# A change to a kernel

A Trainium2 kernel in raw Bass. Each change is traced through the code before it is run; then its result is given, and at the end why.

## The inputs

The reference program's inputs, by name, type and shape:

~~~text
x: float32 [64, 64, 128]
ctx_1024: float32 [64, 64, 128]
mask_BxS2_fk1: float32 [64, 64]
mask_BxS2_ik0: int32 [64, 64]
L0_xattn_Wq: float32 [128, 1024]
L0_xattn_Wk: float32 [128, 1024]
L0_xattn_Wv: float32 [128, 1024]
L0_xattn_Wo: float32 [1024, 128]
L0_ffn_rW1: float32 [128, 512]
L0_ffn_rb1: float32 [512]
L0_ffn_rW2: float32 [512, 512]
L0_ffn_rb2: float32 [512]
L0_ffn_rW3: float32 [512, 8]
L0_ffn_rb3: float32 [8]
L0_ffn_eW1: float32 [8, 128, 512]
L0_ffn_eb1: float32 [8, 512]
L0_ffn_eW2: float32 [8, 512, 128]
L0_ffn_eb2: float32 [8, 128]
L1_xattn_q_w: float32 [128, 128]
L1_xattn_q_b: float32 [128]
L1_xattn_k_w: float32 [128, 128]
L1_xattn_k_b: float32 [128]
L1_xattn_v_w: float32 [128, 128]
L1_xattn_v_b: float32 [128]
L1_ffn_kernel: bfloat16 [128, 128]
L1_ffn_input_scale: float32 [1]
L1_ffn_kernel_scale: float32 [1]
L1_ffn_bias: bfloat16 [128]
L2_xattn_Wq: float32 [128, 128]
L2_xattn_bq: float32 [128]
L2_xattn_Wk: float32 [128, 128]
L2_xattn_bk: float32 [128]
L2_xattn_Wv: float32 [128, 128]
L2_xattn_bv: float32 [128]
L2_xattn_Wo: float32 [128, 128]
L2_xattn_bo: float32 [128]
L2_ffn_router_w: float32 [8, 128]
L2_ffn_w1: float32 [8, 512, 128]
L2_ffn_b1: float32 [8, 512]
L2_ffn_w2: float32 [8, 128, 512]
L2_ffn_b2: float32 [8, 128]
L3_xattn_q_w: float32 [128, 128]
L3_xattn_q_b: float32 [128]
L3_xattn_k_w: float32 [128, 128]
L3_xattn_k_b: float32 [128]
L3_xattn_v_w: float32 [128, 128]
L3_xattn_v_b: float32 [128]
L3_xattn_o_w: float32 [128, 128]
L3_xattn_o_b: float32 [128]
L3_ffn_router_w: float32 [8, 128]
L3_ffn_experts_bias: float32 [8]
L3_ffn_w1: float32 [8, 128, 256]
L3_ffn_w3: float32 [8, 128, 256]
L3_ffn_w2: float32 [8, 256, 128]
L3_ffn_sw1: float32 [1, 128, 256]
L3_ffn_sw3: float32 [1, 128, 256]
L3_ffn_sw2: float32 [1, 256, 128]
~~~

## The kernel

This version passes the check below. Parts that the changes do not touch are left out, as marked.

~~~python
import itertools
from contextlib import ExitStack
import numpy as np
import concourse.bass as bass
from concourse import mybir
F32 = mybir.dt.float32
F32R = mybir.dt.float32r
BF16 = mybir.dt.bfloat16
U32 = mybir.dt.uint32
I32 = mybir.dt.int32
ALU = mybir.AluOpType
ACT = mybir.ActivationFunctionType
AX = mybir.AxisListType.X
P = 128
SEQ = 64
# ... lines 16 to 18 left out
HEADS = 16
PAIRS = HEADS // 2
# ... lines 21 to 73 left out
    def inside(self, n):
        return self.i is not None or 0 <= self.off < n
# ... lines 76 to 90 left out
class Core:
    def __init__(self, nc, stack, args):
        self.nc, self.stack, self.args = nc, stack, args
        self.banks = stack.enter_context(nc.psum_tensor("banks", [P, 8 * 512], F32))
        self.bank = [self.banks[:, 512 * n:512 * n + 512] for n in range(8)]
# ... lines 96 to 107 left out
    def sb(self, name, shape, dt=F32, stack=None):
        return (stack or self.stack).enter_context(self.nc.sbuf_tensor(name, shape, dt))
    def sem(self, name):
        return self.stack.enter_context(self.nc.semaphore(name))
# ... lines 112 to 128 left out
NEWTON_STEPS = 3
# ... lines 130 to 170 left out
def some_links(links, count):
    for _ in itertools.islice(links, count):
        pass
def norm_scale(core, dve, tiles):
    some_links(norm_links(core, dve, tiles), NORM_LINKS)
def normalize(core, u, out, rstd, sem, k=1, c=0):
    at = u.at(k, c)
    one = slice(at, at + 1) if isinstance(at, int) else bass.ds(at, 1)
    ins = core.nc.vector.tensor_scalar(out, tile_of(core.x, u, k, c), core.mean[:, one], rstd[:, one],
                                       ALU.subtract, ALU.mult)
    if sem is not None:
        ins.then_inc(sem, 1)
def allocate(core, names, stack=None):
    for group in names:
        core.groups[group] = GROUPS[group]
        core.loaded[group] = core.sem("loaded_" + group)
        core.loads[group] = DMA_INC * len(GROUPS[group])
# ... lines 188 to 216 left out
        ins = core.nc.vector.bn_stats(core.stats[:, t], core.x[:, t])
# ... lines 218 to 220 left out
def wide_attention(core, later):
# ... lines 222 to 227 left out
    with ExitStack() as stack:
        sb = lambda name, shape, dt=F32: core.sb("wide_" + name, shape, dt, stack)
# ... lines 230 to 243 left out
        probs = [sb("probs0", [P, PAIRS, 2, SEQ])[:], sb("probs1", [P, PAIRS, 2, SEQ])[:], w["wide_wk"][:].rearrange("p (f h k) -> p f h k", f=PAIRS, h=2)]
        top = sb("top", [P, 2, PAIRS])
# ... lines 246 to 255 left out
        scored, topped, shifted, exped, masked = sem("scored"), sem("topped"), sem("shifted"), sem("exped"), sem("masked")
# ... lines 257 to 262 left out
        s_bank, p_bank, o_bank = core.bank[0:2], core.bank[2:4], core.bank[6:8]
# ... lines 264 to 270 left out
        inside = lambda j: 0 <= j < TILES
# ... lines 272 to 274 left out
        with nc.Block() as block:
# ... lines 276 to 311 left out
            def _(pool):
                for s in range(TILES + LAG):
# ... lines 314 to 326 left out
                    if starts_group(s):
# ... lines 328 to 330 left out
                        nc.gpsimd.tensor_tensor(ctx_low[g % SLOTS][:, TOK:], ctx[g % SLOTS][:, 0:SEQ], ctx_high[g % SLOTS][:, TOK:],
                                                ALU.subtract).then_inc(ctx_low_ready, 1)
                    if s == TILES:
                        pool.wait_ge(router_high, 1)
                        nc.gpsimd.tensor_tensor(core.rw1_low[:], w["moe0_rw1"][:], core.rw1_high[:], ALU.subtract).then_inc(router_low, 1)
                    if s == TILES + LAG - 1:
                        pool.wait_ge(router_high, 2)
                        nc.gpsimd.tensor_tensor(core.rw2_low[:], w["moe0_rw2"][:], core.rw2_high[:], ALU.subtract).then_inc(router_low, 1)
                    if s == 2:
                        pool.wait_ge(split_high, 3)
                        nc.gpsimd.tensor_tensor(wv_low[:], w["wide_wv"][:], wv_high[:], ALU.subtract).then_inc(values_split, 1)
            @block.vector
            def _(dve):
# ... lines 344 to 355 left out
                nc.vector.tensor_tensor(wq_low[:], w["wide_wq"][:], wq_high[:], ALU.subtract).then_inc(split_low, 1)
# ... lines 357 to 359 left out
                def between(step, place):
                    if step == 1 and place == 1:
                        first_stats(core, dve, 1)
                        dve.wait_ge(core.first_stats, 2)
                        some_links(to_half, 4)
                    if step == 2:
                        some_links(to_half, 5 if place == 0 else 3 if place == 4 else 0)
                    if step == 3 and place == 1:
                        some_links(to_half, NORM_LINKS)
# ... lines 369 to 375 left out
                    if 12 <= step < 15:
                        if step == 12 and place == 1:
                            dve.wait_ge(core.first_stats, 3)
                        some_links(to_end, 2 if place else 0)
                        if step == 14 and place == 1:
                            some_links(to_end, NORM_LINKS)
# ... lines 382 to 388 left out
                    if 23 <= step < 27:
                        if step == 23 and place == 1:
                            dve.wait_ge(group_stats, HALF_TILES // GROUP)
                        some_links(for_next, 1 if place else 0)
                for s in range(TILES + LAG):
                    p, b, c, e, d = stages(s)
                    between(s, 0)
                    if starts_group(p):
                        dve.wait_ge(high_taken, p // GROUP + 1)
                        nc.vector.tensor_tensor(x_low[:], t_bank[:], x_high[:], ALU.subtract).then_inc(low_taken, 1)
                    if p == 0:
                        dve.wait_ge(split_high, 2)
                        nc.vector.tensor_tensor(wk_low[:], w["wide_wk"][:], wk_high[:], ALU.subtract).then_inc(split_low, 1)
                    between(s, 1)
                    if inside(b):
                        dve.wait_ge(scored, b + 1)
                        for h2 in range(2):
                            nc.vector.tensor_reduce(top[:, h2], by_pair(s_bank[h2]), AX, ALU.max).then_inc(topped, 1)
                        if b >= KEPT:
                            dve.wait_ge(pt_made, 2 * (b - KEPT) + 2)
                        for h2 in range(2):
                            dve.wait_ge(topped, 2 * b + 1 + h2)
                            nc.vector.tensor_tensor(probs[b % KEPT][:, :, h2], by_pair(s_bank[h2]),
                                                    top[:, h2].unsqueeze(2).to_broadcast([P, PAIRS, SEQ]), ALU.subtract
                                                    ).then_inc(shifted, 1)
                    between(s, 2)
                    if inside(c):
                        dve.wait_ge(masked, 2 * c + 2)
                        by_head = probs[c % KEPT].rearrange("p f h k -> p (f h) k")
                        nc.vector.tensor_reduce(total[:].rearrange("p f h -> p (f h)"), by_head, AX, ALU.add).then_inc(summed, 1)
# ... lines 419 to 427 left out
                    if s == TILES + 3:
                        arrived(core, dve, "moe0")
                        for t in range(UNIT):
                            ins = nc.vector.tensor_scalar(core.xhat[:, t], core.x[:, t], core.mean[:, t:t + 1], core.rstd[:, t:t + 1],
                                                          ALU.subtract, ALU.mult)
# ... lines 433 to 435 left out
                    if s == TILES + LAG - 1:
                        dve.wait_ge(next_high, 1)
                        nc.vector.tensor_tensor(core.x_low[:], t_bank[:], core.x_high[:], ALU.subtract).then_inc(low_taken, 1)
# ... lines 439 to 452 left out
                some_links(for_next, NORM_LINKS)
            @block.scalar
            def _(act):
# ... lines 456 to 458 left out
                for s in range(TILES + LAG):
# ... lines 460 to 501 left out
                    if inside(b):
                        for h2 in range(2):
                            act.wait_ge(shifted, 2 * b + 1 + h2)
                            nc.scalar.activation(probs[b % KEPT][:, :, h2], probs[b % KEPT][:, :, h2], ACT.Exp, scale=scale
# ... lines 506 to 525 left out
            def _(pe):
# ... lines 527 to 534 left out
                def turn(e, n):
                    for k in range(4):
                        ins = nc.tensor.transpose(t_bank[:, k * P:(k + 1) * P],
                                                  probs[e % KEPT][:, 4 * n + k].rearrange("p h k -> p (h k)"), w["ident"][:])
# ... lines 539 to 557 left out
                for s in range(TILES + LAG):
                    p, b, c, e, d = stages(s)
                    if inside(b):
                        pe.wait_ge(q_taken, 2 * b + 2)
                        pe.wait_ge(k_taken, 2 * b + 2)
                        if b >= 1:
                            pe.wait_ge(shifted, 2 * b)
                        pe.sem_inc(settled, 1)
                        rows, keys = q_t[b % 2], k_t[b % 2]
                        for t in range(GROUP):
                            for f in range(2):
                                for h2 in range(2):
                                    for n in range(2):
                                        m, at = 2 * t + f, t * P + SEQ * n
                                        ins = nc.tensor.matmul(s_bank[h2 ^ n][half(n), m * SEQ:(m + 1) * SEQ],
                                                               rows[half(h2), f, at:at + SEQ], keys[half(h2), f, at:at + SEQ],
                                                               start=True, stop=True)
                        ins.then_inc(scored, 1)
# ... lines 576 to 656 left out
DUOS = TILES // 2
# ... lines 658 to 661 left out
def narrow_attention(core, name, over_keys, masked_keys, later=(), early=True):
# ... lines 663 to 670 left out
    with ExitStack() as stack:
        sb = lambda n, shape, dt=F32: core.sb(f"{name}_{n}", shape, dt, stack)
# ... lines 673 to 680 left out
        top = sb("top", [P, 4, 8])
        probs = [sb(f"probs{n}", [P, 2, HEADS, SEQ]) for n in range(2)]
# ... lines 683 to 710 left out
        scored, topped, shifted, exped = sem("scored"), sem("topped"), sem("shifted"), sem("exped")
# ... lines 712 to 717 left out
        s_bank = core.bank[0:4]
# ... lines 719 to 726 left out
        with nc.Block() as block:
# ... lines 728 to 745 left out
            def _(pool):
# ... lines 747 to 767 left out
                def spread_columns(u):
                    if masked_keys:
                        if u.past(2):
                            pool.wait_ge(scored, u.at(1, -1))
                        nc.gpsimd.tensor_copy(mask_stage[u.parity][:], duo_of(w["minus_huge"], u)).then_inc(mask_staged, 1)
                    pool.wait_ge(qk_taken, u.at(2, 2))
                    if u.past(1):
                        pool.wait_ge(scored, u.at(1, 0))
# ... lines 776 to 779 left out
                def add_halves(u):
                    for t in range(2):
# ... lines 782 to 784 left out
                        part = probs[u.parity][:, t]
# ... lines 786 to 819 left out
            def _(dve):
# ... lines 821 to 841 left out
                def between(step, place):
                    if 2 <= step < 7:
                        some_links(to_end, 2 if place else 1)
                    if step == 7 and place == 0:
                        some_links(to_end, NORM_LINKS)
                        shifts(SECOND_HALF)
                    if LAG + 8 <= step < LAG + 13:
                        if step == LAG + 8 and place == 0:
                            dve.wait_ge(duo_stats_made, DUOS // 2)
                        some_links(for_next, 2 if place else 1)
                    if over_keys and 3 <= step < 3 + PREPARE_LINKS and place == 1:
                        some_links(prepare, 1)
# ... lines 854 to 856 left out
                def tops(u):
                    dve.wait_ge(scored, u.at(1, 1))
                    nc.vector.tensor_reduce(top[:].rearrange("p j n -> p (j n)"), core.banks[:, 0:4 * 512].rearrange("p (n k) -> p n k", k=SEQ),
                                            AX, ALU.max, negate=not over_keys).then_inc(topped, 1)
# ... lines 861 to 866 left out
                def sums(c):
                    for t in range(2):
                        dve.wait_ge(halved, c.at(2, 1 + t))
                        nc.vector.tensor_reduce(total[:, t * HEADS:(t + 1) * HEADS], halves[:, t], AX, ALU.add
# ... lines 871 to 875 left out
                def shift_down(b):
                    if b.past(2):
                        dve.wait_ge(pt_made, b.at(4, -4))
                    dve.wait_ge(topped, b.at(1, 1))
                    for t in range(2):
                        scored_part = core.banks[:, 0:4 * 512].rearrange("p (j t g k) -> p t j g k", j=4, t=2, k=SEQ)[:, t]
                        ins = nc.vector.tensor_tensor(
                            probs[b.parity][:, t].rearrange("p (j g) k -> p j g k", j=4), scored_part,
                            top[:].rearrange("p j (t g) -> p t j g", t=2)[:, t].unsqueeze(3).to_broadcast([P, 4, 4, SEQ]),
                            ALU.subtract).then_inc(shifted, 1)
# ... lines 886 to 892 left out
                def body(s):
                    f, a, c, b, p = stages(s)
                    between(s.off, 0)
                    if not over_keys:
                        if f.inside(DUOS):
                            take_outputs(f)
                        if b.inside(DUOS):
                            tops(b)
# ... lines 901 to 919 left out
                    if b.inside(DUOS):
                        tops(b)
# ... lines 922 to 924 left out
                    if b.inside(DUOS):
                        shift_down(b)
# ... lines 927 to 932 left out
                some_links(for_next, NORM_LINKS)
                if over_keys:
                    some_links(prepare, PREPARE_LINKS)
            @block.scalar
            def _(act):
                arrived(core, act, name)
                act.wait_ge(norm_ready, 1)
                def body(s):
# ... lines 941 to 963 left out
                    if p.inside(DUOS):
                        act.wait_ge(projected, p.at(1, 1))
                        if p.past(2):
                            act.wait_ge(scored, p.at(1, -1))
# ... lines 968 to 975 left out
                    if b.inside(DUOS) and not over_keys:
# ... lines 977 to 979 left out
                        for n in range(2):
                            nc.scalar.activation(
                                probs[b.parity][:, :, 8 * n:8 * n + 8].rearrange("p t (j g) k -> p j t (g k)", j=2),
                                core.banks[:, 1024 * n:1024 * n + 1024].rearrange("p (j t k) -> p j t k", j=2, t=2),
# ... lines 984 to 995 left out
                    if b.inside(DUOS):
# ... lines 997 to 1008 left out
                        for t in range(2 if over_keys else 0):
                            act.wait_ge(shifted, b.at(2, 1 + t))
                            part = probs[b.parity][:, t].rearrange("p h k -> p (h k)")
# ... lines 1012 to 1014 left out
            def _(pe):
# ... lines 1016 to 1019 left out
                keep_warm(core, s_bank[3], 10)
# ... lines 1021 to 1024 left out
                def scores(u):
                    pe.wait_ge(spread, u.at(1, 1))
                    if u.past(1):
                        pe.wait_ge(shifted if over_keys else exped, u.at(2, 0))
# ... lines 1029 to 1031 left out
                    for t in range(2):
                        out = lambda j, b: s_bank[j][half(b), t * 256:t * 256 + 256]
# ... lines 1034 to 1044 left out
                    ins.then_inc(scored, 1)
                def turn_top(u):
                    pe.wait_ge(topped, u.at(1, 1))
                    for j in range(4):
                        ins = nc.tensor.matmul(top_bank[32 * j:32 * j + 32, 0:P], top[:].rearrange("p j n -> p (j n)"), w["ident"][:],
                                               start=True, stop=True)
                    ins.then_inc(top_turned, 1)
                def lower(u):
                    pe.wait_ge(top_taken, u.at(1, 1))
                    for b in range(2):
                        for j in range(4):
                            r = slice(32 * j, 32 * j + 32)
                            ins = nc.tensor.matmul(s_bank[j][half(b), :], top_t[r, half(b)], w["row_pick"][r, :],
# ... lines 1058 to 1073 left out
                def probs_back(u, t):
                    pe.wait_ge(exped, u.at(2, 1 + t))
                    for n in range(2):
# ... lines 1077 to 1080 left out
                        for g in range(4):
                            f = 4 * n + g
                            ins = nc.tensor.transpose(pt_bank[n][:, g * P:g * P + P],
                                                      probs[u.parity][:, t, 2 * f:2 * f + 2].rearrange("p h k -> p (h k)"),
# ... lines 1085 to 1145 left out
                def attend_over_queries(u):
# ... lines 1147 to 1149 left out
                    for t in range(2):
                        for g in range(2):
                            for j in range(4):
                                f = 4 * g + j
                                ins = nc.tensor.matmul(
                                    h_bank[32 * j:32 * j + 32, (2 * t + g) * P:(2 * t + g + 1) * P],
                                    v_bd[u.parity][:, t, f].rearrange("p b h d -> p (b h d)"),
                                    probs[u.parity][:, t, 2 * f:2 * f + 2].rearrange("p h l -> p (h l)"), start=True, stop=True)
                    ins.then_inc(headed, 1)
                def body(s):
# ... lines 1160 to 1180 left out
                    if s.i is None and s.off == 1:
                        keep_warm(core, s_bank[3], 4)
# ... lines 1183 to 1204 left out
def prepare_product(core, dve, parts, done):
# ... lines 1206 to 1230 left out
    link(nc.vector.tensor_tensor(rounded, rounded, power, ALU.subtract))
# ... lines 1232 to 1240 left out
def fp8_product(core):
    nc, w = core.nc, core.w
    with ExitStack() as stack:
        sb = lambda n, shape, dt=F32: core.sb("fp8_" + n, shape, dt, stack)
# ... lines 1245 to 1253 left out
        shifted = sem("shifted")
# ... lines 1255 to 1261 left out
        with nc.Block() as block:
            @block.vector
            def _(dve):
                def shifts(tiles):
                    nc.vector.scalar_tensor_tensor(shift[:, tiles], core.mean[:, tiles], -1.0, core.rstd[:, tiles],
                                                   ALU.mult, ALU.mult).then_inc(shifted, 1)
# ... lines 1268 to 1270 left out
                def between(u):
                    if u < 2:
                        some_links(to_end, 2)
                    if u == UNITS - 1:
                        some_links(for_next, 2)
                def round_unit(u):
# ... lines 1277 to 1289 left out
                    nc.vector.tensor_tensor(r, r, power[:], ALU.subtract).then_inc(rounding, 1)
# ... lines 1291 to 1303 left out
                for s in range(UNITS + 3):
# ... lines 1305 to 1308 left out
                    if s == 1:
                        some_links(to_end, NORM_LINKS)
                        shifts(SECOND_HALF)
                    if s == UNITS:
                        some_links(for_next, 4)
# ... lines 1314 to 1317 left out
                    if s == UNITS:
                        some_links(for_next, NORM_LINKS)
# ... lines 1320 to 1332 left out
            def _(act):
                act.wait_ge(shifted, 1)
                def normalise_unit(u):
                    if u == UNITS // 2:
                        act.wait_ge(shifted, 2)
# ... lines 1338 to 1409 left out
def sparse_experts(core, name, out=None):
# ... lines 1411 to 1421 left out
    with ExitStack() as stack:
        sb = lambda n, shape, dt=F32: core.sb(f"{name}_{n}", shape, dt, stack)
# ... lines 1424 to 1435 left out
        before = sb("before", [P, 2, (TILES + 1) * EXPERTS], BF16)
# ... lines 1437 to 1491 left out
        with nc.Block() as block:
# ... lines 1493 to 1515 left out
            def _(dve):
                arrived(core, dve, name, "route")
                to_end = norm_links(core, dve, SECOND_HALF)
                for u in range(UNITS):
                    if u == UNITS // 2:
                        some_links(to_end, NORM_LINKS)
# ... lines 1522 to 1524 left out
                    for t in range(UNIT):
                        at = u * UNIT + t
                        ins = nc.vector.tensor_scalar(xhat[u % 4][:, t], core.x[:, at], core.mean[:, at:at + 1],
                                                      core.rstd[:, at:at + 1], ALU.subtract, ALU.mult)
                        if u < UNITS // 2:
                            some_links(to_end, 1)
# ... lines 1531 to 1548 left out
                for k in range(2):
                    if k == 1:
                        link(nc.vector.scalar_tensor_tensor(logits[:], one_hot[:, 0], MASKED, logits[:], ALU.mult, ALU.add))
                    link(nc.vector.tensor_reduce(best[:, k], logits[:], AX, ALU.max))
                    link(nc.vector.tensor_tensor(match[:], logits[:], wide(best[:, k]), ALU.is_equal))
                    link(nc.vector.tensor_tensor(match[:], match[:], per_expert(w["route_reverse"][:]), ALU.mult))
                    link(nc.vector.tensor_reduce(first[:], match[:], AX, ALU.max))
                    link(nc.vector.tensor_tensor(one_hot[:, k], match[:], wide(first[:]), ALU.is_equal))
                nc.vector.tensor_tensor(apart[:], best[:, 1], best[:, 0], ALU.subtract).then_inc(leaned, 1)
# ... lines 1558 to 1570 left out
                link(nc.vector.tensor_reduce(ends[:], sums[:], AX, ALU.add))
                link(nc.vector.tensor_tensor(starts[:], ends[:], blocks_of[:], ALU.subtract))
# ... lines 1573 to 1576 left out
                link(nc.vector.tensor_reduce(pos[:].rearrange("p (k t) -> p k t", k=2), placed[:], AX, ALU.add))
# ... lines 1578 to 1602 left out
                link(nc.vector.tensor_reduce(expert_f[:], passed[:], AX, ALU.add))
# ... lines 1604 to 1774 left out
        sb = lambda n, shape, dt=F32: core.sb("moe3_" + n, shape, dt, stack)
# ... lines 1776 to 1806 left out
                core.rows, bass.IndirectOffsetOnAxis(ap=self.slot[:, k, at:at + 1], axis=0), self.xhat[:, at], None
            ).then_inc(self.sent[t], DMA_INC)
SHARED_FIRST = 26
# ... lines 1810 to 1818 stand in the diff
    hd = D // HEADS
    scale = hd ** -0.5
    flat = "p t c -> p (t c)"
# ... lines 1822 to 1829 left out
    part_of = lambda duo: [n for n, part in enumerate(BACK_PARTS) if duo in part][0]
    with ExitStack() as stack:
        sb = lambda n, shape, dt=F32: core.sb(f"{name}_{n}", shape, dt, stack)
# ... lines 1833 to 1838 left out
        shift = sb("shift", [P, TILES])
        xhat = [sb(f"xhat{n}", [P, 2, P]) for n in range(2)]
        x_t = sb("x_t", [P, 2 * P])
        row_t = [sb(f"row_t{n}", [P, 2, P]) for n in range(2)]
        col_bd = [until_back[:, 6144 + 1024 * n:7168 + 1024 * n].rearrange("p (g c) -> p g c", g=4) for n in range(2)]
        group_bias = sb("group_bias", [P, 4])
        top = sb("top", [P, 4, 8])
        probs = [until_back[:, 2048 * n:2048 * n + 2048].rearrange("p (t h k) -> p t h k", t=2, k=SEQ) for n in range(2)]
        inverse = sb("inverse", [P, 2 * HEADS])
        based = [sb(f"based{n}", [P, 2, P]) for n in range(2)]
        constant = sb("constant", [P, P])
        probs_t = [until_back[:, 4096 + 1024 * n:5120 + 1024 * n].rearrange("p (f q) -> p f q", q=P) for n in range(2)]
        v_bd = [sb(f"v_bd{n}", [P, 2, 2, PAIRS, 2, hd + 1]) for n in range(2)]
# ... lines 1852 to 1857 left out
        scored, topped, shifted = sem("scored"), sem("topped"), sem("shifted")
# ... lines 1859 to 1869 left out
        s_bank, pt_bank, p_bank, h_bank = core.bank[0:4], core.bank[4:6], core.bank[6], core.bank[7]
# ... lines 1871 to 1875 left out
        inside = lambda u: 0 <= u < DUOS
# ... lines 1877 to 1908 left out
        with nc.Block() as block:
# ... lines 1910 to 1937 left out
            def _(pool):
                def bring_back(duo):
                    for t in range(2 * duo, 2 * duo + 2):
                        for k in range(2):
# ... lines 1942 to 1948 stand in the diff
                for h2 in range(2):
                    pool.wait_ge(zeroed, 2 * h2 + 2)
# ... lines 1951 to 1954 left out
                nc.gpsimd.memset(d.xhat[:, :, P:ROW], 0.0).then_inc(filled, 1)
                arrived(core, pool, "const", "dispatch")
# ... lines 1957 to 1963 stand in the diff
                for s in range(STEPS_ALL):
                    c = s - 3
                    if inside(c):
# ... lines 1967 to 1971 left out
                        if BACK_AHEAD + c < DUOS:
                            bring_back(BACK_AHEAD + c)
# ... lines 1974 to 1989 left out
            def _(dve):
# ... lines 1991 to 1999 left out
                def norm_part(g, part):
# ... lines 2001 to 2005 left out
                    if part == 0:
                        dve.wait_ge(duo_stats_made, 2 * g + 2)
                        nc.vector.tensor_tensor(mean, even, odd, ALU.add)
                        nc.vector.tensor_tensor(apart, even, odd, ALU.subtract)
# ... lines 2010 to 2032 left out
                NORM_PARTS = 7 + 3 * NEWTON_STEPS
                def norm_parts(g, first, last):
                    if g in range(QUADS):
                        for part in range(first, last):
                            norm_part(g, part)
                def choose_part(g, part):
# ... lines 2039 to 2042 left out
                    if part == 0 or part == 6:
# ... lines 2044 to 2047 left out
                        mark(nc.vector.tensor_reduce(d.best[:, k], logits[:], AX, ALU.max))
# ... lines 2049 to 2052 left out
                    elif part in (3, 9):
                        mark(nc.vector.tensor_reduce(d.first[:], d.match[:], AX, ALU.max))
# ... lines 2055 to 2058 left out
                    else:
                        nc.vector.tensor_tensor(d.apart[:, QUAD * g:QUAD * g + QUAD], d.best[:, 1], d.best[:, 0], ALU.subtract)
# ... lines 2061 to 2063 left out
                CHOOSE_PARTS = 12
                def choose_parts(g, first, last):
                    if g in range(QUADS):
                        for part in range(first, last):
                            choose_part(g, part)
# ... lines 2069 to 2076 left out
                def tally(g):
                    dve.wait_ge(chosen_made, g + 1)
                    settled()
                    mark(nc.vector.tensor_reduce(d.tally[:], d.chosen[g % 2][:].rearrange("p t e -> p e t"), AX, ALU.add))
# ... lines 2081 to 2090 left out
                def place(g):
# ... lines 2092 to 2096 left out
                    mark(nc.vector.tensor_reduce(d.pos[:].rearrange("p k t -> p (k t)"), d.placed[:].rearrange("p k t e -> p (k t) e"),
                                                 AX, ALU.add))
# ... lines 2099 to 2103 left out
                def add_back(duo, k):
                    if k == 0:
                        dve.wait_ge(came_back[duo], 4 * DMA_INC)
                    else:
                        dve.wait_ge(back_first, duo + 1)
                    for t in range(2 * duo, 2 * duo + 2):
                        ins = nc.vector.scalar_tensor_tensor(core.x[:, t], y_back[:, k, t], core.weight2[:, k, t:t + 1], core.x[:, t],
                                                             ALU.mult, ALU.add)
                    ins.then_inc(back_both if k else back_first, 1)
                def stats_back(duo):
                    dve.wait_ge(back_both, duo + 1)
                    some_stats(core, 2 * duo, 2 * duo + 2).then_inc(back_stats, 1)
                def tiles_back(n):
                    return slice(2 * BACK_PARTS[n].start, 2 * BACK_PARTS[n].stop)
                def links_back(n):
                    dve.wait_ge(back_stats, BACK_PARTS[n].stop)
                    return norm_links(core, dve, tiles_back(n))
                def whole_part(n):
                    for k in range(2):
                        for duo in BACK_PARTS[n]:
                            add_back(duo, k)
                    for duo in BACK_PARTS[n]:
                        stats_back(duo)
                    some_links(links_back(n), NORM_LINKS)
                    shifts(tiles_back(n))
                arrived(core, dve, "const", name, "moe3", "route", "dispatch")
                dve.wait_ge(const_made, 1)
                nc.vector.tensor_tensor(constant[:], y_of(0), w["attn3_bo"][:], ALU.add).then_inc(const_ready, 1)
# ... lines 2132 to 2152 stand in the diff
                        dve.wait_ge(y_made, m - DEEP + 1)
                    nc.vector.tensor_tensor(hidden[m % DEEP][:].rearrange("p f t -> p (f t)"), hid_bank[m % DEEP][:, hid_cols:2 * hid_cols],
                                            gate[m % DEEP][:].rearrange("p f t -> p (f t)"), ALU.mult).then_inc(hid_ready, 1)
# ... lines 2156 to 2171 left out
                for s in range(STEPS_ALL):
                    f, b = s - 4, s - 2
                    duos = BACK_AT.get(s, [])
                    to_back = links_back(BACK_LINKS[s]) if s in BACK_LINKS and not duos else iter(())
                    if s < 2:
                        whole_part(s + 1)
                    norming = (s - 5) // 2 if s % 2 == 1 else None
                    spilled = (s - 6) // 2 if s % 2 == 0 else None
                    choosing = (s - 9) // 2 if s % 2 == 1 else None
                    if inside(f):
# ... lines 2182 to 2191 left out
                        dve.wait_ge(inverted, f + 1)
                        nc.vector.tensor_tensor(
                            heads[:].rearrange("p t (h d) -> p (t h) d", d=hd), pv[:, :, 0:hd],
# ... lines 2195 to 2212 stand in the diff
                    if inside(f):
                        dve.wait_ge(made_y, f + 1)
# ... lines 2215 to 2262 stand in the diff
                multiply(3)
                norm_parts(7, 7, NORM_PARTS)
                finish(0)
# ... lines 2266 to 2272 left out
                choose_parts(6, 0, 6)
                finish(2)
                finish(3)
                choose_parts(6, 6, CHOOSE_PARTS)
# ... lines 2277 to 2280 left out
                choose_parts(7, 0, 6)
# ... lines 2282 to 2285 left out
                choose_parts(7, 6, CHOOSE_PARTS)
# ... lines 2287 to 2305 left out
                route_link(nc.vector.tensor_reduce(ends[:], sums[:], AX, ALU.add))
                route_link(nc.vector.tensor_scalar(passed[:], ends[:], w["route_p"][:, 0:1], None, ALU.is_le))
                nc.vector.tensor_reduce(place_of[:, 0:1], passed[:], AX, ALU.add)
                route_link(nc.vector.tensor_tensor(skipped[:], passed[:], left[:], ALU.mult))
                route_link(nc.vector.tensor_reduce(place_of[:, 1:2], skipped[:], AX, ALU.add))
# ... lines 2311 to 2338 left out
            def _(act):
# ... lines 2340 to 2362 left out
                for s in range(STEPS_ALL):
# ... lines 2364 to 2377 left out
                    if inside(c):
                        take_probs(0)
                    if inside(p):
                        act.wait_ge(projected, p + 1)
                        if p >= 2:
                            act.wait_ge(scored, p - 1)
                        else:
                            act.wait_ge(biased, 1)
                        for g in range(4):
                            ins = nc.scalar.activation(col_bd[p % 2][:, g], p_bank[:, 256:512], ACT.Identity, bias=group_bias[:, g:g + 1],
                                                       scale=w["group_mask"][:, g:g + 1])
# ... lines 2389 to 2455 left out
            def _(pe):
                arrived(core, pe, "ident", name, "moe3", "route")
                nc.tensor.matmul(y_of(0), w["attn3_bv"][:], w["attn3_wo"][:], start=True, stop=True).then_inc(const_made, 1)
                keep_warm(core, s_bank[3], 10)
                pe.wait_ge(const_ready, 1)
                half = lambda b: slice(SEQ * b, SEQ * b + SEQ)
# ... lines 2462 to 2468 stand in the diff
                                r, at = slice(32 * j, 32 * j + 32), t * P + SEQ * b
                                ins = nc.tensor.matmul(s_bank[j][half(b), t * 256:t * 256 + 256], row_t[u % 2][r, t, half(b)],
                                                       col_bd[u % 2][r, :, at:at + SEQ], start=True, stop=True)
                    ins.then_inc(scored, 1)
                def heads_back(u):
                    pe.wait_ge(normed, u + 1)
                    for t in range(2):
                        ins = nc.tensor.transpose(h_bank[:, t * P:(t + 1) * P], heads[:, t], w["ident"][:])
                    ins.then_inc(ht_made, 1)
                def x_back(u):
# ... lines 2479 to 2482 left out
                        pe.wait_ge(qk_taken, 2 * u)
                    for t in range(2):
# ... lines 2485 to 2491 stand in the diff
                        elif u >= 1:
                            pe.wait_ge(pt_taken, 4 * u - 1 + n)
                        if t == 0 and n == 1 and u >= 4:
                            pe.wait_ge(rt_taken, u - 3)
                        for g in range(4):
                            f = 4 * n + g
                            ins = nc.tensor.transpose(pt_bank[n][:, g * P:g * P + P],
                                                      probs[u % 2][:, t, 2 * f:2 * f + 2].rearrange("p h k -> p (h k)"), w["ident"][:])
# ... lines 2500 to 2586 left out
                for s in range(STEPS_ALL):
# ... lines 2588 to 2600 left out
                    if s == 1:
                        keep_warm(core, s_bank[3], 4)
# ... lines 2603 to 2615 left out
                    if 0 <= s - 6 < 12:
                        rows_back(s - 6, 0).then_inc(rt_made, 1)
                    if s == 18:
# ... lines 2619 to 2625 stand in the diff
                pe.wait_ge(v_taken, DUOS)
                pe.wait_ge(added, DUOS)
                pe.wait_ge(logits_taken, 12)
# ... lines 2629 to 2714 left out
def capacity_experts(core):
# ... lines 2716 to 2720 left out
    with ExitStack() as stack:
        sb = lambda n, shape, dt=F32: core.sb(f"moe0_{n}", shape, dt, stack)
# ... lines 2723 to 2757 left out
        with nc.Block() as block:
# ... lines 2759 to 2775 left out
            def _(dve):
                arrived(core, dve, "ident", "moe0", "moe_const")
                def normalise_unit(u):
# ... lines 2779 to 2782 left out
                    for t in range(UNIT):
                        at = u * UNIT + t
                        ins = nc.vector.tensor_scalar(xhat[u % 3][:, t], core.x[:, at], core.mean[:, at:at + 1],
                                                      core.rstd[:, at:at + 1], ALU.subtract, ALU.mult)
# ... lines 2787 to 2814 left out
                def choose(u):
                    logits = small[:, 0:UNIT * EXPERTS].rearrange("p (t e) -> p t e", t=UNIT)
                    dve.wait_ge(logits_made, u + 1)
                    link(nc.vector.tensor_reduce(row[:], logits, AX, ALU.max))
                    link(nc.vector.tensor_tensor(score[:], logits, wide(row[:]), ALU.subtract))
                    dve.wait_ge(squashed, u + 1)
                    link(nc.vector.tensor_reduce(row[:], score[:], AX, ALU.add))
# ... lines 2822 to 2860 left out
                for s in range(STEPS + 1):
                    if s == UNITS + 2:
                        dve.wait_ge(unit_stats_made, UNITS // 2)
                    if s >= UNITS + 2:
                        some_links(for_next, 5 if s < STEPS else NORM_LINKS)
                    if s - 6 in range(UNITS):
                        add_final(s - 6)
                    if 1 <= s < UNITS:
                        dve.wait_ge(high_taken, s)
                        nc.vector.tensor_tensor(x_low[:], t_bank[:], x_high[:], ALU.subtract).then_inc(low_taken, 1)
# ... lines 2871 to 2873 left out
                    if s < UNITS:
# ... lines 2875 to 2877 left out
                        for f in range(nf):
                            dve.wait_ge(r1_high, nf * s + f + 1)
                            nc.vector.tensor_tensor(router1_low[:, f], router1[:, f], router1_high[:, f], ALU.subtract
                                                    ).then_inc(r1_split, 1)
                            if s < 3:
                                some_links(to_end, 2 if f < nf - 1 else NORM_LINKS if s == 2 else 0)
# ... lines 2884 to 3058 left out
                        nc.tensor.matmul(small[:, 0:UNIT * EXPERTS], w["earlier"][:], chosen[:].rearrange("p t e -> p (t e)"),
                                         start=True, stop=True).then_inc(placed, 1)
# ... lines 3061 to 3102 left out
        core = Core(nc, stack, args)
        small = ["const", "attn1", "moe_const", "route", "dispatch", "fp8", "attn2", "attn3"]
        allocate(core, ["ident"] + small)
        core.rows, core.cleared = nc.dram_tensor("moe3_rows", (SLOT_SPACE, ROW), F32).ap(), core.sem("moe3_cleared")
# ... lines 3107 to 3121 left out
        core.results2 = nc.dram_tensor("moe2_results", (FILLED * P, D), F32).ap()
        core.slot2, core.weight2 = core.sb("moe2_slot", [P, 2, TILES], U32), core.sb("moe2_weight", [P, 2, TILES])
# ... lines 3124 to 3180 left out
    earlier = (token[:, None] // SEQ == token[None, :] // SEQ) & (token[:, None] < token[None, :])
# ... lines 3182 to 3237 left out
~~~

## The check

Each version is built for the chip and then run in the instruction-level simulator with its race detector on. The run must end, and the outputs must be finite and agree with the reference within bounds. A version can fail by a data race, a semaphore race, a deadlock, NaN or inf, wrong values, a read of memory that it has not written, or a refusal by the build. The simulator fills memory that was never written with NaN and refuses most reads of bytes that still belong to an earlier tile.

## Change 1, to the kernel above

~~~diff
--- before.py
+++ after.py
@@ -1810,9 +1810,9 @@
 TAKEN_EARLY = 15
 LOADS = 16
 BACK_AHEAD = 8
-BACK_PARTS = [range(0, 1), range(1, 2), range(2, 4), range(4, 6), range(6, 8), range(8, 12), range(12, 16)]
-BACK_AT = {2: [4, 5], 4: [6, 7], 5: [8], 6: [9, 10], 7: [11], 8: [12], 9: [13], 10: [14], 11: [15]}
-BACK_LINKS = {3: 3, 5: 4, 7: 5, 11: 6}
+BACK_PARTS = [range(0, 1), range(1, 2), range(2, 3), range(3, 4), range(4, 6), range(6, 8), range(8, 12), range(12, 16)]
+BACK_AT = {2: [3], 3: [4, 5], 4: [6, 7], 5: [8], 6: [9, 10], 7: [11], 8: [12], 9: [13], 10: [14], 11: [15]}
+BACK_LINKS = {2: 3, 3: 4, 5: 5, 7: 6, 11: 7}
 def attention_into_experts(core, d, out):
     nc, w, args = core.nc, core.w, core.args
     name = "attn3"
@@ -1942,7 +1942,7 @@
                             nc.gpsimd.indirect_dma_start(
                                 y_back[:, k, t], None, core.results2, bass.IndirectOffsetOnAxis(ap=core.slot2[:, k, t:t + 1], axis=0)
                             ).then_inc(came_back[duo], DMA_INC)
-                for duo in range(BACK_AHEAD // 2):
+                for duo in range(3):
                     bring_back(duo)
                 for n in range(2):
                     nc.gpsimd.memset(v_bd[n][:], 0.0).then_inc(zeroed, 1)
@@ -1957,7 +1957,7 @@
                 pool.wait_ge(filled, 1)
                 nc.gpsimd.tensor_copy(d.xhat[:, :, P].bitcast(U32), w["route_dest"][:, 0]).then_inc(d.bumped, 1)
                 pool.wait_ge(d.bumped, 1)
-                for duo in range(BACK_AHEAD // 2, BACK_AHEAD):
+                for duo in range(3, BACK_AHEAD):
                     bring_back(duo)
                 pool.wait_ge(core.cleared, 2 * CLEARS * DMA_INC)
                 pool.wait_ge(const_ready, 1)
@@ -2132,21 +2132,20 @@
                 nc.vector.tensor_scalar(group_bias[:], w["group_mask"][:], w["attn3_bk"][:, 0:1], None, ALU.mult).then_inc(biased, 1)
                 whole_part(0)
                 nc.vector.memset(d.seen[0][:], 0.0).then_inc(seen_made, 1)
-                def tops(u, banks):
-                    for j in banks:
-                        if j == 0:
-                            dve.wait_ge(scored, u + 1)
-                        nc.vector.tensor_reduce(top[:, j], s_bank[j][:].rearrange("p (n k) -> p n k", k=SEQ), AX, ALU.max
-                                                ).then_inc(topped, 1)
-                def shift_down(u, j):
-                    if j == 0 and u >= 2:
+                def tops(u):
+                    dve.wait_ge(scored, u + 1)
+                    nc.vector.tensor_reduce(top[:].rearrange("p j n -> p (j n)"), core.banks[:, 0:4 * 512].rearrange("p (n k) -> p n k", k=SEQ),
+                                            AX, ALU.max).then_inc(topped, 1)
+                def shift_down(u):
+                    if u >= 2:
                         dve.wait_ge(pt_made, 4 * u - 4)
-                    dve.wait_ge(topped, 4 * u + 1 + j)
-                    ins = nc.vector.tensor_tensor(
-                        probs[u % 2][:, :, 4 * j:4 * j + 4], s_bank[j][:].rearrange("p (t g k) -> p t g k", t=2, k=SEQ),
-                        top[:, j].rearrange("p (t g) -> p t g", t=2).unsqueeze(3).to_broadcast([P, 2, 4, SEQ]), ALU.subtract)
-                    if j == 3:
-                        ins.then_inc(shifted, 1)
+                    dve.wait_ge(topped, u + 1)
+                    for t in range(2):
+                        scored_part = core.banks[:, 0:4 * 512].rearrange("p (j t g k) -> p t j g k", j=4, t=2, k=SEQ)[:, t]
+                        nc.vector.tensor_tensor(
+                            probs[u % 2][:, t].rearrange("p (j g) k -> p j g k", j=4), scored_part,
+                            top[:].rearrange("p j (t g) -> p t j g", t=2)[:, t].unsqueeze(3).to_broadcast([P, 4, 4, SEQ]),
+                            ALU.subtract).then_inc(shifted, 1)
                 def multiply(m):
                     dve.wait_ge(gate_ready, m + 1)
                     if m >= DEEP:
@@ -2195,18 +2194,12 @@
                             inverse[:].unsqueeze(2).to_broadcast([P, 2 * HEADS, hd]), ALU.mult).then_inc(normed, 1)
                     if s >= 10 and s % 2 == 0:
                         place((s - 10) // 2)
-                    choose_parts(choosing, 0, 1)
-                    norm_parts(spilled, 7, 9)
+                    for n in range(5):
+                        choose_parts(choosing, n, n + 1)
+                        norm_parts(spilled, 7 + n, 8 + n)
+                        some_links(to_back, 1)
                     if inside(b):
-                        tops(b, (0,))
-                    some_links(to_back, 3)
-                    choose_parts(choosing, 1, 3)
-                    norm_parts(spilled, 9, 11)
-                    if inside(b):
-                        tops(b, (1,))
-                    some_links(to_back, 3)
-                    choose_parts(choosing, 3, 5)
-                    norm_parts(spilled, 11, 13)
+                        tops(b)
                     if s == STEPS_ALL - 1:
                         multiply(0)
                         multiply(1)
@@ -2215,48 +2208,32 @@
                         dve.wait_ge(based_ready, f + 1)
                         nc.vector.tensor_tensor(pair(core.x, f).rearrange(flat), h_bank[:, 256:512], based[f % 2][:].rearrange(flat),
                                                 ALU.add).then_inc(added, 1)
-                        choose_parts(choosing, 5, 6)
-                        norm_parts(spilled, 13, 14)
+                    if inside(b):
+                        shift_down(b)
+                    if inside(f):
                         dve.wait_ge(added, f + 1)
                         nc.vector.bn_stats(core.stats[:, 2 * f], core.x[:, 2 * f])
                         nc.vector.bn_stats(core.stats[:, 2 * f + 1], core.x[:, 2 * f + 1]).then_inc(duo_stats_made, 1)
-                    else:
-                        choose_parts(choosing, 5, 6)
-                        norm_parts(spilled, 13, 14)
-                    choose_parts(choosing, 6, 7)
-                    norm_parts(spilled, 14, 15)
-                    if inside(b):
-                        tops(b, (2,))
-                    some_links(to_back, 3)
                     for duo in duos:
                         add_back(duo, 0)
-                    choose_parts(choosing, 7, 9)
-                    norm_parts(spilled, 15, NORM_PARTS)
-                    norm_parts(norming, 0, 1)
-                    if inside(b):
-                        tops(b, (3,))
-                    some_links(to_back, 3)
+                    choose_parts(choosing, 5, 6)
+                    norm_parts(spilled, 12, 13)
                     for duo in duos:
                         add_back(duo, 1)
-                    choose_parts(choosing, 9, 11)
-                    norm_parts(norming, 1, 2)
-                    for j in range(4):
-                        if inside(b):
-                            shift_down(b, j)
-                        if j == 0:
-                            choose_parts(choosing, 11, 12)
-                            for duo in duos:
-                                stats_back(duo)
-                            if s in BACK_LINKS and duos:
-                                to_back = links_back(BACK_LINKS[s])
-                        else:
-                            some_links(to_back, 4)
-                        if j < 3:
-                            norm_parts(norming, 2 + j, 3 + j)
+                    choose_parts(choosing, 6, 7)
+                    norm_parts(spilled, 13, 14)
+                    for duo in duos:
+                        stats_back(duo)
+                    if s in BACK_LINKS and duos:
+                        to_back = links_back(BACK_LINKS[s])
+                    norm_parts(spilled, 14, NORM_PARTS)
+                    for n in range(7):
+                        choose_parts(choosing, 7 + n, min(8 + n, CHOOSE_PARTS))
+                        norm_parts(norming, n, n + 1)
+                        some_links(to_back, 2)
                     if s in BACK_LINKS:
                         some_links(to_back, NORM_LINKS)
                         shifts(tiles_back(BACK_LINKS[s]))
-                    norm_parts(norming, 5, 7)
                     if choosing in range(QUADS):
                         tally(choosing)
                 multiply(2)
@@ -2462,7 +2439,7 @@
                 def scores(u):
                     pe.wait_ge(qk_taken, 2 * u + 2)
                     if u >= 1:
-                        pe.wait_ge(shifted, u)
+                        pe.wait_ge(shifted, 2 * u)
                     for t in range(2):
                         for b in range(2):
                             for j in range(4):
@@ -2485,7 +2462,7 @@
                         ins = nc.tensor.transpose(p_bank[:, t * P:(t + 1) * P], xhat[u % 2][:, t], w["ident"][:])
                     ins.then_inc(xt_made, 1)
                 def probs_back(u, t):
-                    pe.wait_ge(shifted, u + 1)
+                    pe.wait_ge(shifted, 2 * u + 1 + t)
                     for n in range(2):
                         if t == 1:
                             pe.wait_ge(pt_taken, 4 * u + 1 + n)
@@ -2619,7 +2596,7 @@
                         rows_back(12, 0)
                         rows_back(13, 256).then_inc(rt_made, 1)
                     if s == STEPS_ALL - 2:
-                        pe.wait_ge(shifted, DUOS)
+                        pe.wait_ge(shifted, 2 * DUOS)
                         for m in range(4):
                             to_hidden(m)
                 make_logits(12, 12, 2, pt_bank[0])
~~~

### Trace

1. Hunks in order.
- Constants: `BACK_PARTS` goes from 7 parts to 8 by splitting duos 2 and 3. `BACK_AT` and `BACK_LINKS` are renumbered.
- Pool, two hunks: `range(3)` then `range(3, BACK_AHEAD)`. They touch `y_back`, `came_back[duo]`.
- DVE helpers: `tops(u)` is one reduce over banks 0 to 3. `shift_down(u)` is two subtracts, one per t. `topped` falls from 4 per duo to 1, and `shifted` rises from 1 to 2.
- DVE step body: `choose_parts`, `norm_parts`, `some_links`, `tops`, `shift_down`, `add_back`, `stats_back` are reordered.
- PE: three `shifted` waits are rescaled, in `scores`, `probs_back` and before `to_hidden`.

2. Is the partition of duos complete? The parts are [0], [1], [2], [3], [4,5], [6,7], [8..11], [12..15], which covers 16 duos. `whole_part(0)` runs before the loop, and s=0 and s=1 run parts 1 and 2, which is duos 1 and 2. `BACK_AT` then gives 3; 4,5; 6,7; 8; 9,10; 11; 12; 13; 14; 15. Every duo appears once and in ascending order, which `dve.wait_ge(back_first, duo + 1)` and `back_both` need.

3. Does each `links_back(n)` find its statistics? It waits `back_stats >= BACK_PARTS[n].stop`.
- s=1: part 2 needs 3; duos 0, 1, 2 are done.
- s=2: part 3 needs 4; `stats_back(3)` has just been issued.
- s=3: part 4 needs 6; 4 and 5 are done.
- s=5: part 5 needs 8; 6 and 7 were done at s=4, and 8 follows in s=5.
- s=7: part 6 needs 12; 11 is done in that step.
- s=11: part 7 needs 16; 15 is done in that step.

Every key of `BACK_LINKS` now also has duos, so `to_back` is built after `stats_back` and drained by `some_links(to_back, NORM_LINKS)` before `shifts(tiles_back(...))`. No part is skipped.

4. Could a later duo 3 stall the pipeline in a cycle? Formerly it was ready in s=1; now it is ready at the end of s=2. Duo 4 was ready at the end of s=3, duo 6 at the end of 5, duo 8 at the end of 7, duo 12 at the end of 11, and all these stay. The first duo of each such part is ready at the end of step d-1, and duo 3 now keeps the same distance. DVE step 2 waits `scored >= 1` for b=0, which needs only duo 0. DVE first needs duo 3's scores at s=5. ACT's normalising lines are left out, but `part_of` is computed from `BACK_PARTS`, so its part index follows the split.

5. Is the data for `add_back` fetched in time? `whole_part(2)` needs `came_back[2]`, issued in `range(3)`. Duo 3 is issued after `pool.wait_ge(d.bumped, 1)`. The printed waits before it (`zeroed`, `filled`, `bumped`) are on Pool's own set-up work, plus `arrived(...)` for loads. `const_ready` is waited only after both groups. Each duo has its own semaphore at 4 x `DMA_INC`, four DMAs, full count. The Trainium skill's DMA page says only the full increment shows that the data has landed, and that is what is awaited. Duo 8 comes from Pool at c=0 (step 3) and is used at s=5; duo 15 at c=7 (step 10), used at s=11. Both are unchanged.

6. Are the new operands legal and equal to the old mapping? `core.banks[:, 0:2048]` as `(n k)` gives 32 x 64, and `top` as `(j n)` gives 32; bank j covers n = 8j..8j+7, as before. In the shift, `scored_part` is [P,4,4,64] with free steps 512, 64, 1. `top` at t is [P,4,4] with steps 8, 1, plus a broadcast. The output `probs[u % 2][:, t]` is [P,4,4,64] over heads 4j+g. The old code sent bank j, t, g to head 4j+g, so the values match. There are three free dims each, partitions only in dim 0, all fp32. Only one tensor input is in PSUM, which the Trainium skill's PSUM page allows VectorE.

7. Does `shift_down` read `top` early? `tops(u)` is a single increment, so after duo u `topped` is u+1, and `dve.wait_ge(topped, u + 1)` closes the read-after-write that the Trainium skill's VectorE page says DRAIN alone does not cover. The next `tops(u)` overwrites `top` after both subtracts of the earlier duo: it waits `scored >= u + 1`, and `scores(u)` on PE waits `shifted >= 2u` before it raises `scored`.

8. Semaphore arithmetic for `shifted`: duo 0 ends at 2, duo 7 at 16, duo 15 at 32.
- `scores(u)` waits 2u: u=1 waits 2, u=8 waits 16, u=15 waits 30. All reads of banks 0 to 3 by duo u-1 are over before TensorE writes them.
- `probs_back(u, t)` waits 2u+1+t: u=0 waits 1 then 2; u=15 waits 31 then 32. For t=0 it reads only `probs[..][:, t, ...]` of the finished half; the subtract for t=1 writes the other half.
- The transposes write `pt_bank` (banks 4 and 5) while DVE reads 0 to 3, so an early start at t=0 brings no bank collision.
- `to_hidden` at `STEPS_ALL - 2` waits `2 * DUOS` = 32.

No printed wait in this function retains the old scale.

9. Overwriting `probs[u % 2]`: `pt_made` grows 4 per duo, and `4 * u - 4` at u=2 is 4, all of duo 0; at u=15 it is 56, all of duo 13. Both subtracts follow that wait.

10. Do the parts still all run once? Choose: 0..4, 5, 6, then 7+n for n=0..4; n=5 gives range(12,12) and n=6 gives range(13,12), both empty. Spilled norm: 7..11, 12, 13, 14..15, with `NORM_PARTS` 7+9=16. Norming: 0..6. Links of `None` are skipped by `if g in range(QUADS)`. Norm part 0 for g=0 at s=5 waits `duo_stats_made >= 2`: f=0 at s=4, f=1 at s=5, and those `bn_stats` now precede the loop. For g=5 at s=15 it needs 12, and f=11 has just been issued.

11. Can consecutive parts read stale results without the old filler between? Their inner waits are partly left out. The retained tail runs `norm_parts(7, 7, NORM_PARTS)` and `choose_parts(6, 0, 6)` back to back, so parts 7 to 15 and 0 to 5 have no filler there either; `choose_parts(7, 6, CHOOSE_PARTS)` covers 6 to 11. Parts 0 to 4 of norm are not shown so, which remains open.

12. Does the reorder make a cycle? Choose parts 1 to 4 now precede `scored`; part 0 already did. `shift_down` still follows `added` and now comes before `add_back`, so PE is released sooner. Spilled parts 12 to 14 now follow `add_back(duo, 0)`, but part 15 followed it before, so completion of a quad's norm already depended on `came_back`. `tally` still ends the step. No printed line makes an earlier DVE wait depend on a later one.

13. Weighing: the schedule tables, counts, shapes and mapping agree. The riskiest new access is `probs_back(u, 0)` reading half of `probs` while the other half is written; `pe.wait_ge(shifted, 2 * u + 1 + t)` closes it. The remaining doubt lies in left-out lines, chiefly norm parts 0 to 4 and ACT's shift waits. The forecast is a pass.

Verdict before the run: it passes the check (chance of passing: 86 in 100).

### Result

The version passed the check. It also gave the right result on a Trainium2 chip.

## Why change 1 passed

A near version failed with a data race:

~~~text
PsumBankConflict: PSUM bank conflict (core 0): DVE READ(banks) and the earlier PE WRITE(banks) both use PSUM bank 0, partitions 0-31, and nothing orders them: the earlier instruction is PE instruction #7917 and engine DVE is only synchronized with PE instructions through #7916.
Prior Instruction I-25363 :  PE Matmult out=[dt.float32@banks_set+256:[[4096, 64], [1, 256]]] in=[dt.float32@moe3_until_back_set+6272:[[8192, 32], [256, 4], [1, 64]], dt.float32@attn3_row_t0_set+128:[[256, 32], [1, 64]]] start_tensor_calc=True stop_tensor_calc=True tile_size=(32, 64) tile_position=(0, 0) 
[cut]
~~~

From that version to this one (the hunks that bear on the fault; 4 others are left out):

~~~diff
--- before.py
+++ after.py
@@ -2133,15 +2133,18 @@
                 whole_part(0)
                 nc.vector.memset(d.seen[0][:], 0.0).then_inc(seen_made, 1)
-                scores_of = lambda t: core.banks[:, 0:4 * 512].rearrange("p (j t g k) -> p t j g k", j=4, t=2, k=SEQ)[:, t]
-                def tops(u, t):
-                    dve.wait_ge(scored, 2 * u + 1 + t)
-                    nc.vector.tensor_reduce(top[:, t], scores_of(t), AX, ALU.max).then_inc(topped, 1)
-                def shift_down(u, t):
-                    if t == 0 and u >= 2:
+                def tops(u):
+                    dve.wait_ge(scored, u + 1)
+                    nc.vector.tensor_reduce(top[:].rearrange("p j n -> p (j n)"), core.banks[:, 0:4 * 512].rearrange("p (n k) -> p n k", k=SEQ),
+                                            AX, ALU.max).then_inc(topped, 1)
+                def shift_down(u):
+                    if u >= 2:
                         dve.wait_ge(pt_made, 4 * u - 4)
-                    dve.wait_ge(topped, 2 * u + 1 + t)
-                    nc.vector.tensor_tensor(
-                        probs[u % 2][:, t].rearrange("p (j g) k -> p j g k", j=4), scores_of(t),
-                        top[:, t].unsqueeze(3).to_broadcast([P, 4, 4, SEQ]), ALU.subtract).then_inc(shifted, 1)
+                    dve.wait_ge(topped, u + 1)
+                    for t in range(2):
+                        scored_part = core.banks[:, 0:4 * 512].rearrange("p (j t g k) -> p t j g k", j=4, t=2, k=SEQ)[:, t]
+                        nc.vector.tensor_tensor(
+                            probs[u % 2][:, t].rearrange("p (j g) k -> p j g k", j=4), scored_part,
+                            top[:].rearrange("p j (t g) -> p t j g", t=2)[:, t].unsqueeze(3).to_broadcast([P, 4, 4, SEQ]),
+                            ALU.subtract).then_inc(shifted, 1)
                 def multiply(m):
                     dve.wait_ge(gate_ready, m + 1)
@@ -2446,7 +2439,7 @@
                 def scores(u):
                     pe.wait_ge(qk_taken, 2 * u + 2)
+                    if u >= 1:
+                        pe.wait_ge(shifted, 2 * u)
                     for t in range(2):
-                        if u >= 1:
-                            pe.wait_ge(shifted, 2 * u - 1 + t)
                         for b in range(2):
                             for j in range(4):
@@ -2454,5 +2447,5 @@
                                 ins = nc.tensor.matmul(s_bank[j][half(b), t * 256:t * 256 + 256], row_t[u % 2][r, t, half(b)],
                                                        col_bd[u % 2][r, :, at:at + SEQ], start=True, stop=True)
-                        ins.then_inc(scored, 1)
+                    ins.then_inc(scored, 1)
                 def heads_back(u):
                     pe.wait_ge(normed, u + 1)
~~~

The easiest place to break was PSUM banks 0 to 3, where TensorE writes and VectorE reads the same banks. In `scores(u)` 16 matmuls (2 x 2 x 4) fill both halves, and only the last carries `ins.then_inc(scored, 1)`. The Trainium skill's TensorE page says matmuls complete in program order, so `dve.wait_ge(scored, u + 1)` in `tops` covers all 16. In the other direction, `pe.wait_ge(shifted, 2 * u)` stands before both halves, so duo u-1 has been read completely.

The near version incremented `scored` once per t, and `tops(u, 0)` waited for `2 * u + 1 + t`. Its message shows the result: PE #7917 writes `banks_set+256`, the t=1 columns of bank 0, while DVE is synchronized only through #7916. The DVE instruction is not named. Likely #7916 ends the t=0 group and the reader is `tops(u, 0)`. Disjoint columns do not help: the message counts bank and partitions, and the Trainium skill's PSUM page forbids two engines in one bank and quadrant at once.

The near `pe.wait_ge(shifted, 2 * u - 1 + t)` would also let t=0 writes meet `shift_down(u - 1, 1)` reads (not run separately). The whole-duo `2 * u` excludes that.

The trace in hindsight. The forecast was right. Step 8 decided half of the PSUM question: the waits 2, 16 and 30 recount correctly, and reads by duo u-1 end before TensorE writes. The other direction, that all 16 matmuls of a duo finish before `tops` reads, was never traced; step 4 mentions only `scored >= 1`. Step 13 named `probs_back(u, 0)` as riskiest, which is sound and closed, but the near run shows the `banks` reads were the sharper risk. The doubt in step 11 about norm parts 0 to 4, whose inner waits are left out, and the one in step 13 about ACT's unseen shift waits are settled by the pass for this version. Step 4 also leaned on left-out ACT lines.

To carry over. When reads and writes of shared PSUM banks are regrouped, check both directions by bank and quadrant, not columns: the producer's increment must follow its last write there, and its next wait must cover every read.
